# A change to a kernel

A Trainium2 kernel in raw Bass. Each change is traced through the code before it is run; then its result is given, and at the end why.

## The inputs

From the reference program:

~~~python
kernel_name = 'mk_adj_ffn_d2_adj_r2_2b304d'
~~~

The reference program's inputs, by name, type and shape:

~~~text
x: float32 [8192, 128]
adj: int32 [8192, 8192]
L0_gnn_W: float32 [128, 128]
L0_gnn_a: float32 [256, 1]
L0_ffn_W_gat: float32 [128, 16]
L0_ffn_att_src: float32 [4, 4]
L0_ffn_att_dst: float32 [4, 4]
L0_ffn_b_gat: float32 [16]
L0_ffn_ln_gamma: float32 [16]
L0_ffn_ln_beta: float32 [16]
L0_ffn_W1: float32 [4, 128, 256]
L0_ffn_b1: float32 [4, 256]
L0_ffn_W2: float32 [4, 256, 128]
L0_ffn_b2: float32 [4, 128]
L0_ffn_edge_index: int32 [2, 524288]
L1_gnn_W1: float32 [128, 128]
L1_gnn_b1: float32 [128]
L1_gnn_W2: float32 [128, 128]
L1_gnn_Ww: float32 [1, 128]
L1_gnn_bw: float32 [1]
L1_ffn_router_w: float32 [8, 128]
L1_ffn_w1: float32 [8, 341, 128]
L1_ffn_w2: float32 [8, 128, 341]
L1_ffn_w3: float32 [8, 341, 128]
~~~

## The kernel

This version passes the check below. Parts that the changes do not touch are left out, as marked.

~~~python
import math
from contextlib import ExitStack
import concourse.bass as bass
from concourse import mybir
ALU = mybir.AluOpType
ACT = mybir.ActivationFunctionType
AX = mybir.AxisListType
F32 = mybir.dt.float32
BF16 = mybir.dt.bfloat16
I32 = mybir.dt.int32
U16 = mybir.dt.uint16
U8 = mybir.dt.uint8
FP8 = mybir.dt.float8e4
P = 128
BANK = 512
# ... lines 16 to 19 left out
STEEP = 50.0
# ... lines 21 to 30 left out
class Phase:
# ... lines 32 to 41 left out
    def sbuf(self, name, shape, dtype=F32):
        return self.stack.enter_context(self.nc.sbuf_tensor(f"{self.tag}_{name}", shape, dtype))
    def psum(self, name, shape, dtype=F32):
        return self.stack.enter_context(self.nc.psum_tensor(f"{self.tag}_{name}", shape, dtype))
    def sem(self, name):
        sem = self.nc.alloc_semaphore(f"{self.tag}_{name}")
        self.taken.append(sem.num)
        return sem
    def sems(self, *names):
        return [self.sem(n) for n in names]
def norm_rows(nc, dve, step, X, Y, work, small, rsqrt_ready, sqrt_done, width):
    T = X.shape[1]
# ... lines 54 to 64 left out
def make_identity(nc, ident):
    with Phase(nc, "id") as ph:
        zeroed, made = ph.sems("zeroed", "made")
        with nc.Block() as block:
            @block.gpsimd
            def _(pool):
                nc.gpsimd.memset(ident[:], 0.0).then_inc(zeroed, 1)
                pool.wait_ge(zeroed, 1)
                nc.gpsimd.affine_select(out=ident[:], in_=ident[:], compare_op=ALU.not_equal, fill=1.0, base=0,
                                        pattern=[[-1, P]], channel_multiplier=1).then_inc(made, 1)
                pool.wait_ge(made, 1)
def project_l0(nc, ident, x, W, a, H, WD, work, srow, scol, dcol, low, levels):
    N, D = x.shape
    T = N // P
    G = T // 4
    with Phase(nc, "pj0") as ph:
        X = ph.sbuf("X", [P, T, D])
        XT = ph.sbuf("XT", [P, T, D])
        Wt = ph.sbuf("W", [P, D])
# ... lines 84 to 90 stand in the diff
        diag = ph.sbuf("diag", [2, 2])
        ones = ph.sbuf("ones", [2, P])
        lev = ph.sbuf("lev", [1, 1])
        ext_ok, ext_turned, diag_ok, all_ok = ph.sems("ext_ok", "ext_turned", "diag_ok", "all_ok")
# ... lines 95 to 101 stand in the diff
            def _(sp):
                sp.dma_start(Wt[:], W).then_inc(w_in, 16)
                sp.dma_start(Wlast[:], W[D - 1:D, :].to_broadcast([P, D])).then_inc(last_in, 16)
# ... lines 105 to 110 left out
            def _(dve):
                step = Chain(dve, dve_step)
                dve.wait_ge(last_in, 16)
# ... lines 114 to 116 left out
                dve.wait_ge(x_in, 64)
                norm_rows(nc, dve, step, X, H, work, small, var_ok, sqrt_ok, D)
                nc.vector.tensor_copy(small[:, 2, 0:1], small[:, 1, 0:1]).then_inc(xn_ok, 1)
# ... lines 120 to 127 stand in the diff
                step(nc.vector.memset(H[:, :, D - 1], 1.0))
# ... lines 129 to 134 stand in the diff
                step(nc.vector.tensor_scalar(ext[:, 1:2], ext[:, 1:2], -1.0, None, ALU.mult))
                step(nc.vector.memset(ones[:], 1.0))
                dve.sem_inc(ext_ok, 1)
# ... lines 138 to 142 left out
                step(nc.vector.tensor_scalar(low[:], ext[:, 0:1], -REACH, None, ALU.add))
                step(nc.vector.tensor_tensor(lev[:], ext[0:1, 0:1], ext[0:1, 1:2], ALU.add))
                step(nc.vector.tensor_scalar(lev[:], lev[:], 1.0, 1.0 / REACH, ALU.add, ALU.mult))
                step(nc.vector.tensor_scalar(lev[:], lev[:], 1.0, float(MOST_LEVELS), ALU.add, ALU.min))
                step(nc.vector.tensor_copy(levels[:], lev[:]))
            @block.scalar
# ... lines 149 to 157 stand in the diff
                nc.tensor.transpose(PS[:, 7, 0:D], Wt[:], ident[:]).then_inc(wt_ok, 1)
                pe.wait_ge(wt_out, 1)
                nc.tensor.matmul(PS[:, 7, 128:130], WT[:], a2[:], start=True, stop=True).then_inc(wa_ok, 1)
                pe.wait_ge(xn_ok, 1)
                pe.wait_ge(wa_out, 1)
                for g in range(G):
                    if g >= 2:
                        pe.wait_ge(xt_out, g - 1)
# ... lines 166 to 178 stand in the diff
                nc.tensor.matmul(PS[:, 7, P:P + 2], ones[:], diag[:], start=True, stop=True).then_inc(all_ok, 1)
def project_edges(nc, ident, x, X, W_gat, att_src, att_dst, XT, tab):
    N, D = x.shape
    T = N // P
    G = T // 4
    HE = W_gat.shape[1]
    NH, NE = att_src.shape
    with Phase(nc, "pj1") as ph:
# ... lines 187 to 193 left out
        PS = ph.psum("ps", [P, 4, BANK])
        x_in, w_in, neg_ok, exp_ok, var_ok, sqrt_ok, dve_step, y_ok = ph.sems(
            "x_in", "w_in", "neg_ok", "exp_ok", "var_ok", "sqrt_ok", "dve_step", "y_ok")
        xt_ok, xt_out, h_ok, tab_ok, tab_out = ph.sems("xt_ok", "xt_out", "h_ok", "tab_ok", "tab_out")
        with nc.Block() as block:
            @block.sync
            def _(sp):
                sp.dma_start(Y[:], x.rearrange("(t p) d -> p t d", p=P)).then_inc(x_in, 16)
                sp.dma_start(Wg[:], W_gat).then_inc(w_in, 16)
                for k, v in enumerate((att_src, att_dst)):
                    sp.dma_start(att[:, k, :], v.rearrange("(o h) e -> o (h e)", o=1).to_broadcast([P, HE])).then_inc(w_in, 16)
# ... lines 205 to 208 left out
            def _(dve):
# ... lines 210 to 217 left out
                for g in range(G):
                    if g % 2:
                        dve.wait_ge(xt_ok, g + 1)
                        nc.vector.tensor_copy(XT[:, 4 * g:4 * g + 4, :], PS[:, g % 2, :].rearrange("p (t d) -> p t d", t=4)).then_inc(xt_out, 1)
                dve.wait_ge(h_ok, 1)
# ... lines 223 to 232 left out
            def _(act):
# ... lines 234 to 237 left out
                for g in range(0, G, 2):
                    act.wait_ge(xt_ok, g + 1)
                    nc.scalar.copy(XT[:, 4 * g:4 * g + 4, :], PS[:, g % 2, :].rearrange("p (t d) -> p t d", t=4)).then_inc(exp_ok, 1)
            @block.tensor
            def _(pe):
                pe.wait_ge(y_ok, 1)
                pe.wait_ge(w_in, 48)
                def turned(g):
                    if g % 2:
                        pe.wait_ge(xt_out, g // 2 + 1)
# ... lines 248 to 254 left out
                for g in range(G):
# ... lines 256 to 259 left out
                    ins.then_inc(xt_ok, 1)
# ... lines 261 to 264 left out
                project(G - 1).then_inc(h_ok, 1)
def split_rows(nc, step, pos, rows_per, inv_rows, neg_rows, gap, q_int, rest, flip, q_out, idx_out):
    step(nc.vector.tensor_scalar(q_int, pos, inv_rows, None, ALU.mult))
    step(nc.vector.scalar_tensor_tensor(out=rest, in0=q_int, scalar=neg_rows, in1=pos, op0=ALU.mult, op1=ALU.add))
    step(nc.vector.scalar_tensor_tensor(out=flip, in0=rest, scalar=0.0, in1=q_int, op0=ALU.is_lt, op1=ALU.subtract))
    step(nc.vector.scalar_tensor_tensor(out=q_out, in0=rest, scalar=rows_per, in1=flip, op0=ALU.is_ge, op1=ALU.subtract))
    return nc.vector.scalar_tensor_tensor(out=idx_out, in0=q_out, scalar=gap, in1=pos, op0=ALU.mult, op1=ALU.add)
def sort_edges(nc, ident, edge_index, N, rec, plan, self_idx, self_rec, ctl, endi, endq, cont, repeat):
    E = edge_index.shape[1]
    CE = E // P
# ... lines 275 to 282 left out
    with Phase(nc, "sort") as ph:
# ... lines 284 to 289 left out
        before = ph.sbuf("before", [P, P])
# ... lines 291 to 296 left out
        with Phase(nc, "pack") as pk:
            src = pk.sbuf("src", [P, CE], I32)
            V = pk.sbuf("V", [P, CE])
            plain = pk.sbuf("plain", [P, CE])
            S = [pk.sbuf(f"S{k}", [P, CE], I32) for k in range(2)]
# ... lines 302 to 308 left out
            e_in, made, z_ok, step_p, dve_step, cnt_ok, tot_ok, fill_ok, fill_out = pk.sems(
# ... lines 310 to 522 left out
        with Phase(nc, "place") as pp:
# ... lines 524 to 542 left out
            passed, end_step, plan_ok, plan_out = pp.sems("passed", "end_step", "plan_ok", "plan_out")
# ... lines 544 to 636 left out
def scatter_records(nc, pool, ph, rec, plan, self_idx, self_rec, ctl):
# ... lines 638 to 643 left out
    ahead_in, copied, passed = ph.sem("ahead_in"), ph.sem("part_copied"), ph.sem("scat_passed")
# ... lines 645 to 648 left out
        pool.indirect_dma_start(rec, bass.IndirectOffsetOnAxis(ap=self_idx[:, f:f + 1], axis=0),
                                self_rec[:, f, :], None).then_inc(scat[f], 16)
# ... lines 651 to 678 left out
    T = score.shape[1]
# ... lines 680 to 691 left out
def gate_nodes(nc, ident, rec, tab, runs, carry, ctl, endi, endq, cont, repeat, b_gat, ln_gamma, ln_beta, gates):
    N, TW = tab.shape
# ... lines 694 to 697 left out
    S = NH + HE
# ... lines 699 to 703 left out
    with Phase(nc, "gat") as ph:
        state = ph.sbuf("state", [P, W])
        lastd = ph.sbuf("lastd", [P, 1])
        with Phase(nc, "runs") as pr:
# ... lines 708 to 723 left out
            passed, fill_ok, fill_out = pr.sems("passed", "fill_ok", "fill_out")
# ... lines 725 to 728 left out
            with nc.Block() as block:
# ... lines 730 to 765 left out
                def _(dve):
# ... lines 767 to 782 left out
                    with dve.Fori(0, pairs) as i:
                        step = LoopSteps(dve, dve_step, START + i * (2 * STEPS))
                        now = step.now
# ... lines 786 to 829 left out
                def _(act):
                    pairs = act.value_load(ctl[0:1, 1:2], min_val=1, max_val=LMAX // (2 * CK) - 1)
                    stored = act.snap(pairs * 16 + 1)
# ... lines 833 to 843 left out
        CE = ph.sbuf("CE", [P, NF, 2 * S])
        with Phase(nc, "carry") as pc:
            ends = pc.sbuf("ends", [P, 3, S])
            turned = pc.sbuf("turned", [S, 3, P])
            pen = pc.sbuf("pen", [S, P])
            MC = pc.sbuf("MC", [S, P + 1])
            VC = pc.sbuf("VC", [S, P + 1])
# ... lines 851 to 855 left out
            with nc.Block() as block:
                @block.vector
                def _(dve):
# ... lines 859 to 879 left out
                    nc.vector.tensor_tensor_scan(VC[:, 1:P + 1], ex[:, 1, :], ex[:, 0, :], 0.0, ALU.mult, ALU.add).then_inc(handed_ok, 1)
# ... lines 881 to 887 left out
                def _(pe):
# ... lines 889 to 894 left out
                    nc.tensor.transpose(PS[:, 1, S:2 * S], VC[:, 0:P], ident[0:S, 0:S]).then_inc(back_ok, 1)
# ... lines 896 to 901 left out
                def _(pool):
                    for f in range(NF):
                        pool.indirect_dma_start(RE[:, f, :], None, runs, bass.IndirectOffsetOnAxis(ap=endi[:, f:f + 1], axis=0)).then_inc(run_in, 16)
                    pool.wait_ge(carry_out, 16)
                    for f in range(NF):
                        pool.indirect_dma_start(CE[:, f, :], None, carry, bass.IndirectOffsetOnAxis(ap=endq[:, f:f + 1], axis=0)).then_inc(carry_in, 16)
                    pool.wait_ge(run_in, 16 * NF)
                    pool.wait_ge(carry_in, 16 * NF)
        with Phase(nc, "node") as pn:
# ... lines 911 to 928 left out
            par_in, dve_step, ex_ok, exp_ok, var_ok, sqrt_ok, top_ok, top_exp, gates_ok, gates_out = pn.sems(
                "par_in", "dve_step", "ex_ok", "exp_ok", "var_ok", "sqrt_ok", "top_ok", "top_exp", "gates_ok", "gates_out")
            with nc.Block() as block:
                @block.sync
                def _(sp):
                    for k, v in enumerate((b_gat, ln_gamma, ln_beta)):
                        sp.dma_start(par[:, k, :], v.rearrange("(o c) -> o c", o=1).to_broadcast([P, HE])).then_inc(par_in, 16)
                    sp.dma_start(lastrow[:], tab[N - 1:N, :].to_broadcast([P, TW])).then_inc(same_in, 16)
# ... lines 937 to 941 left out
                def _(dve):
# ... lines 943 to 947 left out
                    def row(k):
                        return par[:, k, :].unsqueeze(1).to_broadcast([P, NF, HE])
# ... lines 950 to 1001 left out
class LoopSteps:
# ... lines 1003 to 1008 left out
    def now(self, ins):
        self.eng.wait_ge(self.sem, self(ins))
def attend_leaky(nc, adj, adjT, H, WD, srow, scol, dcol, low, levels, prop, ident, beside):
    D = prop.shape[2]
    T = prop.shape[1] - 4
    N = T * P
    D1 = D + 1
    RT = 4
    R = RT * P
    NB = N // R
# ... lines 1019 to 1037 stand in the diff
        enough = ph.sbuf("enough", [P, T + RT])
        todo = ph.sbuf("todo", [P, T + RT])
        agg = ph.sbuf("agg", [P, R])
        res = ph.sbuf("res", [P, RT, D1])
        st = ph.sbuf("st", [P, 3, RT])
# ... lines 1043 to 1062 stand in the diff
            with eng.Fori(0, n) as l:
                if level_start is not None:
                    level_start(l)
                with eng.Fori(0, NB) as i:
                    body(l, i, l * NB + i, l * (NB + 1) + i)
                if level_end is not None:
                    level_end(l)
            return n
        with nc.Block() as block:
            @block.gpsimd
            def _(pool):
# ... lines 1074 to 1086 stand in the diff
                    act.wait_ge(ev_ok, l + 1)
                    nc.scalar.activation(flat[:], flat[:], ACT.Exp, scale=0.01)
# ... lines 1089 to 1125 stand in the diff
                for b in range(NAT):
                    act.sem_inc(stored[b], 16)
                n = nested(act, level_start, body, lambda l: lift(l * NB + NB, l * (NB + 1) + NB))
                all_stored = act.snap(n * (16 * NB * C // NAT) + 16)
                for b in range(NAT):
                    act.wait_ge(stored[b], all_stored)
                    act.sem_inc(passed, 1)
            @block.vector
            def _(dve):
                def level_start(l):
                    step = LoopSteps(dve, dve_step, START + l * (AT_LEVEL + (NB + 1) * IN_BODY))
                    step.now(nc.vector.tensor_scalar(ev[:], dcol[:], low[:, 0:1], REACH, ALU.subtract, ALU.min))
                    step.now(nc.vector.tensor_scalar(fe[:, 0, :], ev[:], -FLAT, None, ALU.max))
                    step.now(nc.vector.tensor_tensor(flat[:], fe[:, 0, :], fe[:, 1, :], ALU.subtract))
                    step.now(nc.vector.tensor_copy(fe[:, 1, :], fe[:, 0, :]))
                    dve.sem_inc(ev_ok, 1)
                    step.now(nc.vector.tensor_scalar(enough[:, RT:], scol[:], low[:, 0:1], STEEP, ALU.add, ALU.is_ge))
                    step(nc.vector.tensor_scalar(enough[:, RT:], enough[:, RT:], 0.5 * math.exp(0.99 * STEEP), 5e-7, ALU.mult, ALU.max))
# ... lines 1144 to 1150 stand in the diff
                    dve.wait_ge(projected, e + 2)
                    step.now(nc.vector.tensor_copy(res[:].rearrange("p (b s) c -> p b s c", b=2), RES[:, :, :, 0:D1]))
                    dve.sem_inc(res_out, 1)
                    step(nc.vector.tensor_scalar(st[:, 1, :], res[:, :, D], 1e-30, None, ALU.max))
                    step.now(nc.vector.tensor_tensor(st[:, 0, :], res[:, :, D], enough[:, rows], ALU.is_gt))
                    step.now(nc.vector.tensor_tensor(st[:, 0, :], st[:, 0, :], todo[:, rows], ALU.mult))
                    step(nc.vector.tensor_tensor(todo[:, rows], todo[:, rows], st[:, 0, :], ALU.subtract))
                    step.now(nc.vector.reciprocal(st[:, 2, :], st[:, 1, :]))
# ... lines 1159 to 1187 stand in the diff
                    finish(step, l * (NB + 1) + NB, slice(T, T + RT))
                    nc.vector.tensor_scalar(low[:], low[:], -REACH, None, ALU.add).then_inc(low_ok, 1)
                    dve.wait_ge(low_ok, l + 1)
# ... lines 1191 to 1197 stand in the diff
                dve.sem_inc(res_out, 1)
                nc.vector.memset(fe[:], 0.0)
                step = LoopSteps(dve, dve_step)
                step(nc.vector.memset(todo[:], 1.0))
                step.now(nc.vector.memset(prop[:], 0.0))
                dve.wait_ge(sum_ok, 1)
                nc.vector.tensor_scalar(agg[:, 0:P], OUT[:, 0:P], 1.0 / N, None, ALU.mult).then_inc(sum_out, 1)
                dve.wait_ge(mean_ok, 1)
                nc.vector.tensor_copy(mean[:], RES[:, 0, 0, 0:D]).then_inc(mean_out, 1)
                n = nested(dve, level_start, body, level_end)
                with dve.Fori(0, T) as t:
                    row = prop[:, bass.ds(t + RT, 1), :].rearrange("p a d -> p (a d)")
# ... lines 1210 to 1231 stand in the diff
                    for t in range(RT):
# ... lines 1233 to 1248 stand in the diff
                    ins = nc.tensor.matmul(OUT[:, 0:P], H[:, k, :], one[:], start=(k == 0), stop=(k == T - 1))
                ins.then_inc(sum_ok, 1)
# ... lines 1251 to 1260 stand in the diff
    G = T // 4
    HID = W1.shape[0]
    with Phase(nc, "pj2") as ph:
# ... lines 1264 to 1267 left out
        bias = ph.sbuf("bias", [P, 3])
        c12 = ph.sbuf("c12", [D, 2])
        small = ph.sbuf("small", [P, 3, T])
        scol = ph.sbuf("scol", [P, T])
# ... lines 1272 to 1276 left out
        PS = ph.psum("ps", [P, 5, BANK])
        w_in, rep_ok, c_ok, c_out, var_ok, sqrt_ok, dve_step, h_ok, t_ok, t_out, d_ok = ph.sems(
            "w_in", "rep_ok", "c_ok", "c_out", "var_ok", "sqrt_ok", "dve_step", "h_ok", "t_ok", "t_out", "d_ok")
        ext_ok, turned_ok, diag_ok, all_ok, u_ok = ph.sems("ext_ok", "turned_ok", "diag_ok", "all_ok", "u_ok")
        with nc.Block() as block:
            @block.sync
            def _(sp):
# ... lines 1284 to 1286 left out
                sp.dma_start(bias[:, 0:1], b1.rearrange("(h o) -> h o", o=1)).then_inc(w_in, 16)
                sp.dma_start(bias[:, 1:2], bw.rearrange("(o c) -> o c", o=1).to_broadcast([P, 1])).then_inc(w_in, 16)
            @block.vector
            def _(dve):
                step = Chain(dve, dve_step)
                dve.wait_ge(w_in, 80)
                nc.vector.tensor_copy(wrep[:], wcol[:].to_broadcast([HID, P])).then_inc(rep_ok, 1)
# ... lines 1294 to 1297 left out
                dve.sem_inc(h_ok, 1)
                for g in range(G):
                    dve.wait_ge(t_ok, g + 1)
                    if g >= 2:
                        dve.wait_ge(d_ok, g - 1)
                    nc.vector.tensor_copy(FT[g % 2][:], PS[:, g % 2, :].rearrange("p (t d) -> p t d", d=D)).then_inc(t_out, 1)
                dve.wait_ge(d_ok, G)
# ... lines 1305 to 1332 left out
            def _(pe):
# ... lines 1334 to 1336 left out
                nc.tensor.matmul(PS[:, 3, 2:3], wrep[:], bias[:, 0:1], start=True, stop=True).then_inc(c_ok, 1)
                pe.wait_ge(c_out, 1)
                pe.wait_ge(h_ok, 1)
                for g in range(G + 1):
# ... lines 1341 to 1346 left out
                    if g:
# ... lines 1348 to 1351 left out
                        ins.then_inc(d_ok, 1)
# ... lines 1353 to 1356 left out
def attend_levels(nc, adjT, F, row_w, dcol, low, levels, prop, anyrow, ident):
    T, D = F.shape[1], F.shape[2]
    N = T * P
    D1 = D + 1
    QT = adjT.shape[3] // P
    JB = 8
    C = T // JB
    NQ = T // QT
    HQ = T // 4
    NBUF = 4
    GB = 2
    assert NQ % GB == 0 and C % NBUF == 0
    with Phase(nc, "at1") as ph:
# ... lines 1370 to 1376 left out
        OUT = ph.psum("out", [P, GB, QT, BANK])
        used, fin, dve_step, ev_ok, exp_ok, left_ok, part_ok, split_ok, passed = ph.sems(
            "used", "fin", "dve_step", "ev_ok", "exp_ok", "left_ok", "part_ok", "split_ok", "passed")
        in_b = [ph.sem(f"in{b}") for b in range(NBUF)]
# ... lines 1381 to 1383 left out
        def nested(eng, level_start, body):
            n = eng.value_load(levels[0:1, 0:1], min_val=1, max_val=MOST_LEVELS)
            with eng.Fori(0, n) as l:
                if level_start is not None:
                    level_start(l)
                with eng.Fori(0, NQ // GB) as i:
                    body(l, i, l * (NQ // GB) + i)
        with nc.Block() as block:
            @block.sync
            def _(sp):
                def body(l, i, q):
                    for g in range(GB):
                        for c in range(C):
                            k = g * C + c
                            sp.wait_ge(used, q * (GB * C) + k + 1)
                            sp.sem_inc(passed, 1)
                            sp.dma_start(MB[c % NBUF][:], adjT[i * GB + g, :, c * JB:(c + 1) * JB, :]).then_inc(in_b[c % NBUF], 16)
                nested(sp, None, body)
            @block.tensor
            def _(pe):
                def body(l, i, q):
                    for g in range(GB):
                        for c in range(C):
                            k = g * C + c
                            pe.wait_ge(in_b[c % NBUF], q * (16 * GB * C // NBUF) + 16 * (k // NBUF + 1))
                            pe.sem_inc(passed, 1)
                            if c == 0:
                                for x in range(QT):
                                    pe.wait_ge(fin, q * (GB * QT) + g * QT + x + 1)
                                pe.sem_inc(passed, 1)
# ... lines 1414 to 1419 left out
                        pe.sem_inc(passed, 1)
                pe.sem_inc(used, NBUF)
                nested(pe, lambda l: (pe.wait_ge(split_ok, l + 1), pe.sem_inc(passed, 1)), body)
            @block.scalar
            def _(act):
                def level_start(l):
                    act.wait_ge(ev_ok, l + 1)
                    nc.scalar.activation(ev[:], ev[:], ACT.Exp).then_inc(exp_ok, 1)
                    for h in range(4):
                        for k in range(2):
                            act.wait_ge(left_ok, l * 8 + 2 * h + k + 1)
                            nc.scalar.activation(parts[:, h * HQ:(h + 1) * HQ, k, :], left[h % 2][:], ACT.Copy).then_inc(part_ok, 1)
# ... lines 1432 to 1435 left out
            def _(dve):
                def level_start(l):
                    step = LoopSteps(dve, dve_step, START + l * (AT_LEVEL + NQ // GB * IN_BODY))
                    step.now(nc.vector.tensor_scalar(ev[:], dcol[:], low[:, 0:1], LEVEL, ALU.subtract, ALU.min))
                    step.now(nc.vector.tensor_scalar(low[:], low[:], -LEVEL, None, ALU.add))
                    dve.sem_inc(ev_ok, 1)
                    dve.wait_ge(exp_ok, l + 1)
                    step.now(nc.vector.tensor_scalar(ev[:], ev[:], 1.0 / BYTE_ONE, None, ALU.mult))
                    for h in range(4):
                        ts = slice(h * HQ, (h + 1) * HQ)
                        e = ev[:, ts]
                        step(nc.vector.tensor_copy(left[h % 2][:, :, D], e))
                        step.now(nc.vector.tensor_tensor(left[h % 2][:, :, 0:D], F[:, ts, :], e.unsqueeze(2).to_broadcast([P, HQ, D]), ALU.mult))
                        for k in range(2):
                            dve.sem_inc(left_ok, 1)
                            dve.wait_ge(part_ok, l * 8 + 2 * h + k + 1)
                            step.now(nc.vector.tensor_tensor(left[h % 2][:], left[h % 2][:], parts[:, ts, k, :], ALU.subtract))
                        ins = nc.vector.tensor_copy(parts[:, ts, 2, :], left[h % 2][:])
                    ins.then_inc(split_ok, 1)
                def finish(step, i, q, g, x):
# ... lines 1456 to 1467 left out
                    row = prop[:, t, :].rearrange("p a d -> p (a d)")
                    step.now(nc.vector.scalar_tensor_tensor(out=row, in0=res[:, 1, 0:D], scalar=st[:, 3:4], in1=row, op0=ALU.mult, op1=ALU.add))
                def body(l, i, q):
# ... lines 1471 to 1481 left out
def route_l1(nc, ident, X, F, anyrow, router_w, w1, w2, w3, XT, G, up, gate, down):
    T, D = X.shape[1], X.shape[2]
# ... lines 1484 to 1487 left out
    with Phase(nc, "rt") as ph:
# ... lines 1489 to 1499 left out
        PS = ph.psum("ps", [P, 7, BANK])
        w_in, var_ok, sqrt_ok, dve_step, y_ok, t_ok, t_out, l_ok, ex_ok, exp_ok = ph.sems(
            "w_in", "var_ok", "sqrt_ok", "dve_step", "y_ok", "t_ok", "t_out", "l_ok", "ex_ok", "exp_ok")
        r_ok, r_out, turned, up_out, gate_out, down_out = ph.sems("r_ok", "r_out", "turned", "up_out", "gate_out", "down_out")
# ... lines 1504 to 1589 left out
def experts(nc, tag, X, XT, G, hidden, up, down, gate=None, b1=None, b2=None, gates=None, out=None):
    T, D = X.shape[1], X.shape[2]
# ... lines 1592 to 1598 left out
    with Phase(nc, tag) as ph:
# ... lines 1600 to 1606 left out
        in_ok, one_ok, h_ok, silu_ok, hid_ok, y_ok, y_used, x_out = ph.sems(
# ... lines 1608 to 1610 left out
        with nc.Block() as block:
# ... lines 1612 to 1625 left out
            def _(pe):
                def hidden_part(g, e, k):
# ... lines 1628 to 1633 left out
                    ins.then_inc(h_ok, 1)
# ... lines 1635 to 1659 left out
            def _(act):
                if gate is None:
                    act.dma_start(G[:], gates.rearrange("(t p) e -> p t e", p=P)).then_inc(gates_in, 16)
                    act.wait_ge(in_ok, 16 * n_in)
                with act.Fori(0, NG) as g:
                    for e in range(NE):
                        for k, (o, n) in enumerate(parts):
                            u = e * K + k
                            act.wait_ge(h_ok, g * U + u + 1)
                            if gate is None:
                                nc.scalar.activation(HH[e % 2][k][0:n, :], HP[0:n, u % 2, 0, :], ACT.Gelu,
                                                     bias=b1col[0:n, e, k:k + 1]).then_inc(hid_ok, 1)
# ... lines 1672 to 1674 left out
            def _(dve):
# ... lines 1676 to 1680 left out
                def add(g, e, gx, ex):
# ... lines 1682 to 1684 left out
                    for q in range(GT):
                        t = bass.ds(gx * GT + q, 1)
                        xt = X[:, t, :].rearrange("p a d -> p (a d)")
                        ins = nc.vector.scalar_tensor_tensor(out=xt, in0=YP[:, ex % 2, q * D:(q + 1) * D],
# ... lines 1689 to 1715 left out
def graph_network(nc, x, adj, L0_gnn_W, L0_gnn_a, L0_ffn_W_gat, L0_ffn_att_src, L0_ffn_att_dst, L0_ffn_b_gat,
# ... lines 1717 to 1719 left out
    N, D = x.shape
    T = N // P
# ... lines 1722 to 1725 left out
    LMAX = (-(-(L0_ffn_edge_index.shape[1] + N) // (P * CHUNK)) + 1) * CHUNK
    def dram(name, shape, dtype=F32):
        return nc.dram_tensor(name, shape, dtype).ap()
    adjT = dram("adjT", (T // 4, P, T, 4 * P), U8)
    rec = dram("rec", (P * LMAX, 2), I32)
    plan = dram("plan", (P, L0_ffn_edge_index.shape[1] // P + 16, 3), I32)
    tab = dram("tab", (N, HE + 2 * NH))
# ... lines 1733 to 1738 stand in the diff
        repeat = top.sbuf("repeat", [P, T])
        endi = top.sbuf("endi", [P, T], I32)
        endq = top.sbuf("endq", [P, T], I32)
        cont = top.sbuf("cont", [P, T])
# ... lines 1743 to 1745 left out
        sort_edges(nc, ident, L0_ffn_edge_index, N, rec, plan, self_idx, self_rec, ctl, endi, endq, cont, repeat)
        wide = top.sbuf("X", [P, T + 4, D])
        X = wide[:, 4:, :]
# ... lines 1749 to 1755 stand in the diff
            levels = ph.sbuf("levels", [1, 1], I32)
            project_l0(nc, ident, x, L0_gnn_W, L0_gnn_a, H, WD, X, srow, scol, dcol, low, levels)
            attend_leaky(nc, adj, adjT, H, WD, srow, scol, dcol, low, levels, wide, ident,
                         beside=lambda pool, at: scatter_records(nc, pool, at, rec, plan, self_idx, self_rec, ctl))
        with Phase(nc, "f0") as ph:
            XT = ph.sbuf("XT", [P, T, D])
# ... lines 1762 to 1764 left out
            G = ph.sbuf("G", [P, T, NE0])
# ... lines 1766 to 1771 left out
        XT = top.sbuf("XT", [P, T, D])
        with Phase(nc, "g1") as ph:
            row_w = ph.sbuf("row_w", [P, T])
            dcol = ph.sbuf("dcol", [P, T])
            low = ph.sbuf("low", [P, 1])
# ... lines 1777 to 1779 left out
        G = top.sbuf("G", [P, T, NE1])
# ... lines 1781 to 1800 left out
~~~

## The check

Each version is built for the chip and then run in the instruction-level simulator with its race detector on. The run must end, and the outputs must be finite and agree with the reference within bounds. A version can fail by a data race, a semaphore race, a deadlock, NaN or inf, wrong values, a read of memory that it has not written, or a refusal by the build. The simulator fills memory that was never written with NaN and refuses most reads of bytes that still belong to an earlier tile. The race detector takes semaphore waits and drains, with what follows from them, as order. Queue order serves between TensorE's matmuls and transposes, except in the row-tile case below; on another engine it does not order a compute instruction's write after an earlier compute instruction's read, whatever the distance. It also counts as data races, when nothing orders them, two engines on one PSUM bank and 32-partition quadrant, reads included; two matmuls from different row tiles of one tiling mode into one bank and quadrant; and two Pool instructions in which different Q7 cores both read or both write the same 16 partitions, the cores being counted from each operand's start partition. A wait on an engine's compute instruction covers its earlier compute instructions. Most reads of SBUF or PSUM bytes last written under another tensor's name are refused, padding included.

## Change 1, to the kernel above

~~~diff
--- before.py
+++ after.py
@@ -84,7 +84,7 @@
         WT = ph.sbuf("WT", [P, D])
         a2 = ph.sbuf("a2", [P, 2])
         wa = ph.sbuf("wa", [P, 2])
-        wd = ph.sbuf("wd", [P, P])
+        srows = ph.sbuf("srows", [T, P])
         small = ph.sbuf("small", [P, 3, T])
         ext = ph.sbuf("ext", [P, 2])
         ext2 = ph.sbuf("ext2", [2, 1])
@@ -95,7 +95,8 @@
         PS = ph.psum("ps", [P, 8, BANK])
         x_in, w_in, var_ok, sqrt_ok, dve_step, xn_ok, wt_ok, wt_out, wa_ok, wa_out = ph.sems(
             "x_in", "w_in", "var_ok", "sqrt_ok", "dve_step", "xn_ok", "wt_ok", "wt_out", "wa_ok", "wa_out")
-        xt_ok, xt_out, d_ok, d_out, last_in = ph.sems("xt_ok", "xt_out", "d_ok", "d_out", "last_in")
+        xt_ok, xt_out, d_ok, last_in = ph.sems("xt_ok", "xt_out", "d_ok", "last_in")
+        scol_ok, s_turned, s_rows, s_out = ph.sems("scol_ok", "s_turned", "s_rows", "s_out")
         Wlast = ph.sbuf("Wlast", [P, D])
         with nc.Block() as block:
             @block.sync
@@ -120,8 +121,7 @@
                 dve.wait_ge(wt_ok, 1)
                 nc.vector.tensor_copy(WT[:], PS[:, 7, 0:D]).then_inc(wt_out, 1)
                 dve.wait_ge(wa_ok, 1)
-                step(nc.vector.tensor_copy(wa[:], PS[:, 7, 128:130]))
-                nc.vector.tensor_copy(wd[:], wa[:, 0:1].to_broadcast([P, P])).then_inc(wa_out, 1)
+                nc.vector.tensor_copy(wa[:], PS[:, 7, 128:130]).then_inc(wa_out, 1)
                 for g in range(G):
                     dve.wait_ge(xt_ok, g + 1)
                     nc.vector.tensor_copy(XT[:, 4 * g:4 * g + 4, :], PS[:, g % 2, :].rearrange("p (t d) -> p t d", t=4)).then_inc(xt_out, 1)
@@ -129,6 +129,7 @@
                 dve.wait_ge(d_ok, G)
                 both = PS[:, 6, 0:2 * T].rearrange("p (t k) -> p t k", k=2)
                 step(nc.vector.tensor_copy(scol[:], both[:, :, 0]))
+                dve.sem_inc(scol_ok, 1)
                 step(nc.vector.tensor_copy(dcol[:], both[:, :, 1]))
                 step(nc.vector.tensor_reduce(ext[:, 0:1], dcol[:], AX.X, ALU.max))
                 step(nc.vector.tensor_reduce(ext[:, 1:2], dcol[:], AX.X, ALU.min))
@@ -149,9 +150,12 @@
             def _(act):
                 act.wait_ge(var_ok, 1)
                 nc.scalar.activation(small[:, 1, :], small[:, 2, :], ACT.Sqrt).then_inc(sqrt_ok, 1)
-                for g in range(G):
-                    act.wait_ge(d_ok, g + 1)
-                    nc.scalar.copy(srow[:, BANK * g:BANK * g + BANK], PS[:, 4 + g % 2, :]).then_inc(d_out, 1)
+                act.wait_ge(s_turned, 1)
+                nc.scalar.copy(srows[:], PS[0:T, 5, 0:P]).then_inc(s_rows, 1)
+                act.wait_ge(s_rows, 1)
+                act.dma_start(srow[0:N, :].rearrange("(t p) o -> t (p o)", p=P), srows[:]).then_inc(s_out, 16)
+                act.dma_start(srow[N:, :].rearrange("(t p) o -> t (p o)", p=P), srows[0:4, :]).then_inc(s_out, 16)
+                act.wait_ge(s_out, 32)
             @block.tensor
             def _(pe):
                 pe.wait_ge(w_in, 48)
@@ -166,13 +170,12 @@
                     for k in range(4):
                         ins = nc.tensor.transpose(PS[:, g % 2, k * P:(k + 1) * P], H[:, 4 * g + k, :], ident[:])
                     ins.then_inc(xt_ok, 1)
-                    if g >= 2:
-                        pe.wait_ge(d_out, g - 1)
                     pe.wait_ge(xt_out, g + 1)
                     for k in range(4):
-                        nc.tensor.matmul(PS[:, 6, 2 * (4 * g + k):2 * (4 * g + k) + 2], XT[:, 4 * g + k, :], wa[:], start=True, stop=True)
-                    ins = nc.tensor.matmul(PS[:, 4 + g % 2, :], wd[:], XT[:, 4 * g:4 * g + 4, :], start=True, stop=True)
+                        ins = nc.tensor.matmul(PS[:, 6, 2 * (4 * g + k):2 * (4 * g + k) + 2], XT[:, 4 * g + k, :], wa[:], start=True, stop=True)
                     ins.then_inc(d_ok, 1)
+                pe.wait_ge(scol_ok, 1)
+                nc.tensor.transpose(PS[0:T, 5, 0:P], scol[:], ident[:]).then_inc(s_turned, 1)
                 pe.wait_ge(ext_ok, 1)
                 nc.tensor.transpose(PS[0:2, 7, 0:P], ext[:], ident[:]).then_inc(ext_turned, 1)
                 pe.wait_ge(diag_ok, 1)
@@ -1019,19 +1022,29 @@
     JB = CW // P
     C = T // JB
     LAG = 3
+    PROJECT = 4
     NBUF = 4
     NAT = 2
-    TURN_BACK = 6
-    assert C % NBUF == 0 and T % 2 == 0
+    V = T // 2
+    VC = JB // 2
+    ON_ACT = (1, 4, 6)
+    assert C % NBUF == 0 and V % 8 == 0
+    def copies(v):
+        act = (v + 1) // 8 * len(ON_ACT) + sum(k <= v % 8 for k in ON_ACT) if (v + 1) % 8 else (v + 1) // 8 * len(ON_ACT)
+        return act, v + 1 - act
+    def copier(v):
+        return 0 if v % 8 in ON_ACT else 1
+    PER_BLOCK = copies(V - 1)
     with Phase(nc, "at0") as ph:
         AD = [ph.sbuf(f"adj{b}", [P, RT, CW], I32) for b in range(NBUF)]
         AT = [ph.sbuf(f"turned{b}", [P, JB, R], U8) for b in range(NAT)]
-        RL = [ph.sbuf(f"rl{b}", [P, R]) for b in range(NBUF)]
-        PT = [ph.sbuf(f"pt{b}", [P, R]) for b in range(NBUF)]
+        RL = [ph.sbuf(f"rl{b}", [P, 2, R]) for b in range(NBUF)]
+        PT = [ph.sbuf(f"pt{b}", [P, 2, R]) for b in range(NBUF)]
         flat = ph.sbuf("flat", [P, T])
         fe = ph.sbuf("fe", [P, 2, T])
         steep = ph.sbuf("steep", [P, T])
         ev = ph.sbuf("ev", [P, T])
+        qs = ph.sbuf("qs", [P, R])
         qraw = ph.sbuf("qraw", [P, R])
         qrow = ph.sbuf("qrow", [P, R])
         less = ph.sbuf("less", [P, 1])
@@ -1043,20 +1056,19 @@
         mean = ph.sbuf("mean", [P, D])
         one = ph.sbuf("one", [P, P])
         identS = ph.sbuf("identS", [P, P], BF16)
-        TP = [ph.psum(f"tp{b}", [P, R]) for b in range(NBUF)]
+        TP = [ph.psum(f"tp{b}", [P, 2, R]) for b in range(2)]
         OUT = ph.psum("out", [P, R])
         RES = ph.psum("resp", [P, 2, 2, 256])
         start_ok, sum_ok, sum_out, mean_ok, mean_out, dve_step, passed = ph.sems(
             "start_ok", "sum_ok", "sum_out", "mean_ok", "mean_out", "dve_step", "passed")
         turned, relud, made, mult, agg_out, projected, res_out, ev_ok, exp_ok, q_ok, q_out = ph.sems(
             "turned", "relud", "made", "mult", "agg_out", "projected", "res_out", "ev_ok", "exp_ok", "q_ok", "q_out")
-        h_ok, low_ok = ph.sems("h_ok", "low_ok")
+        h_ok, low_ok, s_in = ph.sems("h_ok", "low_ok", "s_in")
         copied = [ph.sem("copied_act"), ph.sem("copied_dve")]
         in_b = [ph.sem(f"in{b}") for b in range(NBUF)]
         stored = [ph.sem(f"stored{b}") for b in range(NAT)]
         adj_t = adj.rearrange("(q t p) (c w) -> q c t p w", p=P, t=RT, w=CW)
         bits = [AD[b][:].rearrange("p t w -> p (t w)").bitcast(FP8).rearrange("p (t w k) -> p t w k", t=RT, k=4) for b in range(NBUF)]
-        RAHEAD = 2
         START, AT_LEVEL, IN_BODY = 2, 8, 9
         def nested(eng, level_start, body, level_end):
             n = eng.value_load(levels[0:1, 0:1], min_val=1, max_val=MOST_LEVELS)
@@ -1074,13 +1086,23 @@
                 beside(pool, ph)
             @block.sync
             def _(sp):
+                def row(i):
+                    return srow[bass.ds(i * R, R), :].rearrange("(o c) k -> o (c k)", o=1).to_broadcast([P, R])
+                def level_start(l):
+                    sp.wait_ge(q_ok, l * (NB + 1) + 1)
+                    sp.sem_inc(passed, 1)
+                    sp.dma_start(qs[:], row(0)).then_inc(s_in, 16)
                 def body(l, i, q, e):
                     for c in range(C):
-                        sp.wait_ge(turned, q * T + (c + 1) * JB)
+                        sp.wait_ge(turned, q * V + (c + 1) * VC)
                         sp.sem_inc(passed, 1)
                         for t in range(RT):
                             sp.dma_start(AD[c % NBUF][:, t, :], adj_t[i, c, t]).then_inc(in_b[c % NBUF], 16)
-                nested(sp, None, body, None)
+                        if c == 0:
+                            sp.wait_ge(q_ok, e + 2)
+                            sp.sem_inc(passed, 1)
+                            sp.dma_start(qs[:], row(i + 1)).then_inc(s_in, 16)
+                nested(sp, level_start, body, None)
             @block.scalar
             def _(act):
                 def level_start(l):
@@ -1089,37 +1111,38 @@
                     nc.scalar.activation(steep[:], ev[:], ACT.Exp, scale=0.99).then_inc(exp_ok, 1)
                     act.wait_ge(q_ok, l * (NB + 1) + 1)
                     nc.scalar.activation(qrow[:], qraw[:], ACT.Exp, scale=0.99).then_inc(q_out, 1)
-                def relu(q, e, u):
-                    act.wait_ge(made, q * T + u + 1)
-                    if u == 0:
+                def relu(q, e, v):
+                    act.wait_ge(made, q * V + v + 1)
+                    if v == 0:
                         act.wait_ge(q_out, e + 1)
-                    nc.scalar.activation(RL[u % NBUF][:], qrow[:], ACT.Relu, bias=less[:], scale=steep[:, u:u + 1]).then_inc(relud, 1)
-                def copy(q, u):
-                    c = u // JB
-                    if u % JB == 0:
-                        act.wait_ge(stored[c % NAT], q * (16 * C // NAT) + 16 * (c // NAT) + 16)
-                    act.wait_ge(turned, q * T + u + 1 + NBUF * JB)
-                    nc.scalar.copy(AT[c % NAT][:, u % JB, :], TP[u % NBUF][:]).then_inc(copied[0], 1)
+                    for k in range(2):
+                        u = 2 * v + k
+                        ins = nc.scalar.activation(RL[v % NBUF][:, k, :], qrow[:], ACT.Relu, bias=less[:], scale=steep[:, u:u + 1])
+                    ins.then_inc(relud, 1)
+                def copy(q, v):
+                    c = v // VC
+                    act.wait_ge(stored[c % NAT], q * (16 * C // NAT) + 16 * (c // NAT) + 16)
+                    act.wait_ge(turned, q * V + v + 1 + NBUF * VC)
+                    nc.scalar.copy(AT[c % NAT][:, 2 * (v % VC):2 * (v % VC) + 2, :], TP[v % 2][:]).then_inc(copied[0], 1)
                 def store(i, q, c):
                     for x in range(2):
-                        act.wait_ge(copied[x], q * (T // 2) + (c + 1) * (JB // 2) + 2)
+                        act.wait_ge(copied[x], q * PER_BLOCK[x] + copies((c + 1) * VC - 1)[x] + 1)
                     act.dma_start(adjT[i, :, c * JB:(c + 1) * JB, :], AT[c % NAT][:]).then_inc(stored[c % NAT], 16)
                 def lift(q, e):
-                    act.wait_ge(mult, q * T + NBUF)
+                    act.wait_ge(mult, q * V + NBUF)
                     act.wait_ge(projected, e + 1)
                     nc.scalar.copy(agg[:], OUT[:]).then_inc(agg_out, 1)
                 def body(l, i, q, e):
-                    for u in range(T + RAHEAD):
-                        if u < T:
-                            relu(q, e, u)
-                        if u == RAHEAD:
+                    for v in range(V):
+                        relu(q, e, v)
+                        if v == 0:
                             lift(q, e)
-                        if u >= RAHEAD and (u - RAHEAD) % 2 == 0:
-                            copy(q, u - RAHEAD)
-                        if u % JB == RAHEAD + 3 and u > JB:
-                            store(i, q, u // JB - 1)
-                    act.wait_ge(q_ok, e + 2)
-                    act.wait_ge(relud, q * T + T)
+                        if v and copier(v - 1) == 0:
+                            copy(q, v - 1)
+                        if v % VC == 2 and v > VC:
+                            store(i, q, v // VC - 1)
+                    act.wait_ge(q_ok, e + 3)
+                    act.wait_ge(relud, q * V + V)
                     nc.scalar.activation(qrow[:], qraw[:], ACT.Exp, scale=0.99).then_inc(q_out, 1)
                     store(i, q, C - 1)
                 act.sem_inc(projected, 1)
@@ -1144,7 +1167,8 @@
                     dve.wait_ge(exp_ok, l + 1)
                     step.now(nc.vector.tensor_tensor(H[:], H[:], flat[:].unsqueeze(2).to_broadcast([P, T, D]), ALU.mult))
                     dve.sem_inc(h_ok, 1)
-                    step.now(nc.vector.tensor_scalar(qraw[:], srow[:, 0:R], low[:, 0:1], STEEP, ALU.add, ALU.min))
+                    dve.wait_ge(s_in, l * (16 * (NB + 1)) + 16)
+                    step.now(nc.vector.tensor_scalar(qraw[:], qs[:], low[:, 0:1], STEEP, ALU.add, ALU.min))
                     dve.sem_inc(q_ok, 1)
                     dve.sem_inc(passed, 1)
                 def finish(step, e, rows):
@@ -1159,29 +1183,32 @@
                     step.now(nc.vector.tensor_tensor(st[:, 2, :], st[:, 2, :], st[:, 0, :], ALU.mult))
                     step.now(nc.vector.tensor_tensor(res[:, :, 0:D], res[:, :, 0:D], st[:, 2, :].unsqueeze(2).to_broadcast([P, RT, D]), ALU.mult))
                     step.now(nc.vector.tensor_tensor(prop[:, rows, :], prop[:, rows, :], res[:, :, 0:D], ALU.add))
-                def copy(q, u):
-                    c = u // JB
-                    if u % JB == 1:
-                        dve.wait_ge(stored[c % NAT], q * (16 * C // NAT) + 16 * (c // NAT) + 16)
-                    dve.wait_ge(turned, q * T + u + 1 + NBUF * JB)
-                    nc.vector.tensor_copy(AT[c % NAT][:, u % JB, :], TP[u % NBUF][:]).then_inc(copied[1], 1)
-                def weigh(q, u):
-                    dve.wait_ge(copied[u % 2], q * (T // 2) + u // 2 + 3)
-                    dve.wait_ge(relud, q * T + u + 1)
-                    dve.wait_ge(mult, q * T + u + 1)
-                    nc.vector.scalar_tensor_tensor(out=PT[u % NBUF][:], in0=RL[u % NBUF][:], scalar=1.0, in1=AT[u // JB % NAT][:, u % JB, :],
+                def copy(q, v):
+                    c = v // VC
+                    dve.wait_ge(stored[c % NAT], q * (16 * C // NAT) + 16 * (c // NAT) + 16)
+                    dve.wait_ge(turned, q * V + v + 1 + NBUF * VC)
+                    nc.vector.tensor_copy(AT[c % NAT][:, 2 * (v % VC):2 * (v % VC) + 2, :], TP[v % 2][:]).then_inc(copied[1], 1)
+                def weigh(q, v):
+                    x = copier(v)
+                    dve.wait_ge(copied[x], q * PER_BLOCK[x] + copies(v)[x] + 1)
+                    dve.wait_ge(relud, q * V + v + 1)
+                    dve.wait_ge(mult, q * V + v + 1)
+                    nc.vector.scalar_tensor_tensor(out=PT[v % NBUF][:], in0=RL[v % NBUF][:], scalar=1.0,
+                                                   in1=AT[v // VC % NAT][:, 2 * (v % VC):2 * (v % VC) + 2, :],
                                                    op0=ALU.add, op1=ALU.mult).then_inc(made, 1)
                 def body(l, i, q, e):
                     step = LoopSteps(dve, dve_step, START + AT_LEVEL + l * (AT_LEVEL + (NB + 1) * IN_BODY) + i * IN_BODY)
-                    for u in range(T):
-                        if u % 2 == 0:
-                            copy(q, u + 1)
-                        weigh(q, u)
-                        if u == TURN_BACK + 4:
+                    copy(q, 0)
+                    for v in range(V):
+                        if v + 1 < V and copier(v + 1) == 1:
+                            copy(q, v + 1)
+                        weigh(q, v)
+                        if v == PROJECT + 3:
                             finish(step, e, bass.ds(i * RT, RT))
-                        if u == T // 2:
+                        if v == V // 2:
                             dve.wait_ge(q_out, e + 1)
-                            nc.vector.tensor_scalar(qraw[:], srow[:, bass.ds(i * R + R, R)], low[:, 0:1], STEEP, ALU.add, ALU.min).then_inc(q_ok, 1)
+                            dve.wait_ge(s_in, e * 16 + 32)
+                            nc.vector.tensor_scalar(qraw[:], qs[:], low[:, 0:1], STEEP, ALU.add, ALU.min).then_inc(q_ok, 1)
                     assert step.n == IN_BODY, step.n
                 def level_end(l):
                     step = LoopSteps(dve, dve_step, START + AT_LEVEL + l * (AT_LEVEL + (NB + 1) * IN_BODY) + NB * IN_BODY)
@@ -1191,7 +1218,6 @@
                 nc.vector.memset(one[:], 1.0)
                 nc.vector.memset(less[:], -1.0)
                 nc.vector.memset(OUT[:], 0.0)
-                nc.vector.memset(srow[:, N:N + R], 0.0)
                 nc.vector.memset(enough[:, 0:RT], 0.0)
                 nc.vector.tensor_scalar(identS[:], ident[:], 1.0 / BYTE_ONE, None, ALU.mult).then_inc(start_ok, 1)
                 dve.sem_inc(made, NBUF)
@@ -1210,22 +1236,27 @@
                     nc.vector.scalar_tensor_tensor(out=row, in0=mean[:], scalar=todo[:, bass.ds(t + RT, 1)], in1=row, op0=ALU.mult, op1=ALU.add)
             @block.tensor
             def _(pe):
-                def room(q, u):
-                    c = u // JB
-                    if u % JB == 0:
+                def room(q, v):
+                    c = v // VC
+                    if v % VC == 0:
                         pe.wait_ge(in_b[c % NBUF], q * (64 * C // NBUF) + 64 * (c // NBUF) + 64)
-                    pe.wait_ge(copied[u % 2], q * (T // 2) + u // 2 + 1)
-                def turn(u):
-                    c = u // JB
-                    for t in range(RT):
-                        o = (u % JB) * P
-                        ins = nc.tensor.matmul(TP[u % NBUF][:, t * P:(t + 1) * P], bits[c % NBUF][:, t, o:o + P, 0], identS[:], start=True, stop=True)
+                    x = copier((v - 2) % V)
+                    pe.wait_ge(copied[x], q * PER_BLOCK[x] + (copies(v - 2)[x] if v >= 2 else copies(V + v - 2)[x] - PER_BLOCK[x]) + 1)
+                def turn(v):
+                    c = v // VC
+                    for k in range(2):
+                        for t in range(RT):
+                            o = (2 * v + k) % JB * P
+                            ins = nc.tensor.matmul(TP[v % 2][:, k, t * P:(t + 1) * P], bits[c % NBUF][:, t, o:o + P, 0], identS[:], start=True, stop=True)
                     ins.then_inc(turned, 1)
-                def multiply(q, e, u):
-                    if u == 0:
+                def multiply(q, e, v):
+                    if v == 0:
                         pe.wait_ge(agg_out, e + 1)
-                    pe.wait_ge(made, q * T + u + 1 + NBUF)
-                    nc.tensor.matmul(OUT[:], H[:, u, :], PT[u % NBUF][:], start=(u == 0), stop=(u == T - 1)).then_inc(mult, 1)
+                    pe.wait_ge(made, q * V + v + 1 + NBUF)
+                    for k in range(2):
+                        u = 2 * v + k
+                        ins = nc.tensor.matmul(OUT[:], H[:, u, :], PT[v % NBUF][:, k, :], start=(u == 0), stop=(u == T - 1))
+                    ins.then_inc(mult, 1)
                 def project(e):
                     pe.wait_ge(agg_out, e + 1)
                     pe.wait_ge(res_out, e + 1)
@@ -1233,16 +1264,16 @@
                         ins = nc.tensor.matmul(RES[:, t // 2, t % 2, 0:D1], agg[:, t * P:(t + 1) * P], WD[:], start=True, stop=True)
                     ins.then_inc(projected, 1)
                 def body(l, i, q, e):
-                    for u in range(T + LAG):
-                        if u < T:
-                            room(q, u)
-                        if u >= LAG:
-                            multiply(q, e, u - LAG)
+                    for v in range(V + LAG):
+                        if v < V:
+                            room(q, v)
+                        if v >= LAG:
+                            multiply(q, e, v - LAG)
                         else:
                             pe.sem_inc(passed, 1)
-                        if u < T:
-                            turn(u)
-                        if u == TURN_BACK:
+                        if v < V:
+                            turn(v)
+                        if v == PROJECT:
                             project(e)
                 pe.wait_ge(start_ok, 1)
                 for k in range(T):
@@ -1251,10 +1282,10 @@
                 pe.wait_ge(sum_out, 1)
                 nc.tensor.matmul(RES[:, 0, 0, 0:D], agg[:, 0:P], WD[:, 0:D], start=True, stop=True).then_inc(mean_ok, 1)
                 pe.wait_ge(mean_out, 1)
-                pe.sem_inc(turned, NBUF * JB)
+                pe.sem_inc(turned, NBUF * VC)
                 pe.sem_inc(mult, NBUF)
                 for x in range(2):
-                    pe.sem_inc(copied[x], 2)
+                    pe.sem_inc(copied[x], 1)
                 nested(pe, lambda l: (pe.wait_ge(h_ok, l + 1), pe.sem_inc(passed, 1)), body, lambda l: project(l * (NB + 1) + NB))
 def project_l1(nc, X, H, work, row_w, dcol, low, levels, ident, W1, b1, W2, Ww, bw):
     T, D = X.shape[1], X.shape[2]
@@ -1733,6 +1764,7 @@
     runs = dram("runs", (P * LMAX, 2 * NH + HE))
     carry = dram("carry", (P, 2 * (NH + HE)))
     gates0 = dram("gates0", (N, NE0))
+    srow = dram("srow", (N + 4 * P, 1))
     with Phase(nc, "top") as top:
         ident = top.sbuf("ident", [P, P])
         ctl = top.sbuf("ctl", [1, 4], I32)
@@ -1749,7 +1781,6 @@
         with Phase(nc, "g0") as ph:
             H = ph.sbuf("H", [P, T, D])
             WD = ph.sbuf("WD", [P, D + 1])
-            srow = ph.sbuf("srow", [P, N + 4 * P])
             scol = ph.sbuf("scol", [P, T])
             dcol = ph.sbuf("dcol", [P, T])
             low = ph.sbuf("low", [P, 1])
~~~

### Trace

1. Hunks in order.
- project_l0 tiles: `wd` goes, `srows` [T, P] comes.
- project_l0 semaphores: `d_out` goes; `scol_ok, s_turned, s_rows, s_out` come.
- project_l0 vector: `wa_out` moves onto the copy of `wa`; `scol_ok` is raised after `scol`.
- project_l0 scalar: one copy of PS bank 5, then two DMAs into `srow`, which is now in DRAM.
- project_l0 tensor: the `wd` matmuls into banks 4 and 5 go; one transpose of `scol` into bank 5 comes.
- attend_leaky constants and tiles: work goes in pairs v (V = T // 2); RL and PT double; `qs` is new; TP becomes 2 tiles of [P, 2, R]; `s_in` is new.
- attend_leaky sync: `level_start` and the body load `qs` from `srow`, gated by `q_ok`.
- attend_leaky scalar: pairs, uneven copy split, and the closing `q_ok` wait goes from e + 2 to e + 3.
- attend_leaky vector: `qraw` is built from `qs` after `s_in`; pairs.
- attend_leaky vector prologue: the memset of `srow`'s tail goes.
- attend_leaky tensor: pairs; prologue increments `turned` by NBUF * VC and each `copied` by 1.
- graph_network: `srow` moves from SBUF to DRAM (N + 4P, 1).

2. project_l0: is `srow` written before it is read? `scol` is copied, `scol_ok` rises, and PE waits for it before `transpose(PS[0:T, 5, 0:P], scol[:], ident[:])`. ACT waits `s_turned`, copies into `srows`, waits `s_rows`, then issues two DMAs on disjoint rows (0..N-1 and N..N+511) and waits `s_out` 32. Both have landed by then, 16 each. The tail rows receive `srows[0:4]`, so they are finite. The `sem_inc` after `step(...)` follows the idiom of `ext_ok`; the body of Chain is left out. DVE reads bank 6 meanwhile while PE writes banks 5 and 7, different banks.

3. The removed `d_out` wait guarded banks 4 and 5 against ACT's copies. Those copies and matmuls are gone, and bank 5 now has one writer and one reader, joined by `s_turned`. Removing `wd` leaves no reader of it in the printed lines.

4. Space. With R = 512 fp32, RL and PT each gain 4 * 2048 bytes, together 16384; `qs` adds 2048, so 18432 per partition. `srow` gave back 4N + 2048. The old store point `u % JB == RAHEAD + 3` with RAHEAD = 2 needs JB of at least 6; C is at least 4. For JB = 8 and C = 4, T = 32 and N = 4096, which returns exactly 18432. PSUM: TP takes 4 banks, OUT 1, RES 2, so 7 of 8. Each matmul writes 128 columns inside one bank.

5. Are the uneven `copied` counts right? Per eight pairs ACT copies 1, 4, 6 and DVE copies 0, 2, 3, 5, 7. `copies(0)` = (0, 1), `copies(1)` = (1, 1), `copies(7)` = (3, 5). `room(0, 0)` uses pair V - 2, residue 6, ACT: `copies(V - 2)[0] - PER_BLOCK[0]` is 0, wait 1, met by the prologue. `room(0, 1)` uses pair V - 1, DVE, wait 1, also met. `room(0, 2)` waits for DVE's copy of pair 0: 0 + 1 + 1 = 2. These counts agree.

6. Could the pair pipeline itself lock? PE at v waits `copied` of v - 2, then `made` of v - 3, then turns v. DVE copies v + 1 before weighing v, needing turn v + 1, which needs `made` of v - 2: earlier on DVE. ACT runs relu v (needs `made` of v - 4), then the copy of v - 1. No cycle shows. With VC = 4, the reuse of an AT slot at v follows turn v, hence weigh v - 3, past the old reader v - 8. `turned` for SP: chunk c needs (c + 1) * VC, and the prologue gives 4 * VC, so `turned` itself admits four chunks from the start.

7. Now `q_ok`. SP at l = 0 runs `sp.wait_ge(q_ok, l * (NB + 1) + 1)`, that is 1, then `sp.dma_start(qs[:], row(0)).then_inc(s_in, 16)`. DVE's `level_start` runs `dve.wait_ge(s_in, l * (16 * (NB + 1)) + 16)`, that is 16, then makes `qraw` and only afterwards `dve.sem_inc(q_ok, 1)`. Who raises `q_ok` from 0 to 1 before that?

8. Every increment of `q_ok` has to be found. In DVE's code there are two: the `sem_inc` in `level_start`, after the `s_in` wait, and the `.then_inc(q_ok, 1)` in the body at v == V // 2, which follows `level_start` in program order. DVE's prologue raises `made` by NBUF and `res_out` by 1, then goes through `sum_ok` and `mean_ok` into `nested`. ACT's prologue raises `projected` and `stored`. PE's raises `turned`, `mult` and `copied`. SP has no prologue; it goes straight to `nested(sp, level_start, body, None)`. Pool runs `beside`, whose signature carries no `q_ok`. With the diff, all lines of these blocks are in view.

9. Is `s_in` raised elsewhere? Only SP's two `qs` DMAs raise it, and the second follows the first in SP's queue, itself behind `q_ok` at e + 2. So SP waits for DVE's `q_ok`, and DVE waits for SP's `s_in`: a cycle in the first level.

10. The other thresholds fit an intended start of 1. SP's e + 2 in body 0 is 2, ACT's closing `q_ok, e + 3` is 3, while the printed increments give 1 after `level_start` and 2 after body 0. Even past the first cycle, the e + 2 wait would meet the same hold: body 0's increment needs `s_in` at `e * 16 + 32`, which needs SP's second load. ACT's `level_start` wait of 1 is unchanged, which suits a count from 0.

11. Does another failure come earlier? DVE reaches `level_start` after the mean is made, PE then waits for `h_ok`, which DVE does raise, and goes on until `in_b`, which SP never feeds: SP's chunk loads come after its stuck `level_start`. No bytes of `qs` are read before the hold, and the project_l0 accesses closed in steps 2 and 3.

12. Forecast: the `q_ok` / `s_in` cycle is certain on every schedule at level 0, ahead of anything in the pair loop. The run should stop with SP and DVE waiting on each other.

Verdict before the run: it deadlocks (chance of passing: 3 in 100).

### Result

The version deadlocked.

~~~text
DeadlockException: Deadlock detected!
simulate(): machine quiescent with 7 timeline(s) still parked — deadlock:
  Core 0: DVE waits for SP, SP waits for DVE.
  The program has branches, so an instruction said to be still to come may never run.
  Core 0: DVE is stuck at I-2456 (TensorScalarPtr, kernel.py:1171): at0_s_in (Sem120) is 0 and must be >= 16. SP I-1794 (DMACopy, kernel.py:1094) would add 16, but comes 1 instruction after I-1793, where SP is stuck; 1 more instruction would add to it.
  Core 0: SP is stuck at I-1793 (EventSemaphore, just before kernel.py:1094): at0_q_ok (Sem116) is 0 and must be >= 1. DVE I-2460 (EventSemaphore, just after kernel.py:1171) would add 1, but comes 2 instructions after I-2456, where DVE is stuck; 1 more instruction would add to it.
  Core 0: ACT is stuck at I-2044 (Activation, kernel.py:1113): at0_q_ok (Sem116) is 0 and must be >= 1. DVE I-2460 (EventSemaphore, just after kernel.py:1171) would add 1, but comes 2 instructions after I-2456, where DVE is stuck; 1 more instruction would add to it.
  Core 0: PE is stuck at I-9153 (FusedRegOps, just before kernel.py:1250): at0_in0 (Sem123) is 0 and must be >= 64. SP I-1814 (DMACopy, kernel.py:1100) would add 16, but comes 7 instructions after I-1793, where SP is stuck; 7 more instructions would add to it.
  Core 0: PL is stuck at I-3627 (EventSemaphore, just before kernel.py:39): barrier_Pool_Activation_PE_DVE_SP_gather (Sem96) is 0 and must be >= 4. ACT I-3618 (Drain) would add 1, but comes 170 instructions after I-2044, where ACT is stuck; 87 more instructions would add to it.
~~~

## Trying a fix

Step 9 found it: DVE at 1171 needs `at0_s_in` 16, SP at 1793 needs `at0_q_ok` 1. DVE's prologue must supply one free-buffer credit, as step 10's thresholds expect; ACT's level-start threshold (1113) must rise to 2, otherwise the credit admits it before `qraw` is written.

~~~diff
--- before.py
+++ after.py
@@ -1110,5 +1110,5 @@
                     nc.scalar.activation(flat[:], flat[:], ACT.Exp, scale=0.01)
                     nc.scalar.activation(steep[:], ev[:], ACT.Exp, scale=0.99).then_inc(exp_ok, 1)
-                    act.wait_ge(q_ok, l * (NB + 1) + 1)
+                    act.wait_ge(q_ok, l * (NB + 1) + 2)
                     nc.scalar.activation(qrow[:], qraw[:], ACT.Exp, scale=0.99).then_inc(q_out, 1)
                 def relu(q, e, v):
@@ -1223,4 +1223,5 @@
                 dve.sem_inc(made, NBUF)
                 dve.sem_inc(res_out, 1)
+                dve.sem_inc(q_ok, 1)
                 nc.vector.memset(fe[:], 0.0)
                 step = LoopSteps(dve, dve_step)
~~~

With the credit, `q_ok` is e + 2 before body i's increment and e + 3 after it, which fits SP's and ACT's body waits. Each load of `qs` follows its last reader, and SP's first load starts at once. ACT's 2 keeps `qraw` ordered at every level. The risk is a fault in the pair pipeline that the deadlock hid; its counts for `copied`, `stored`, `turned` and `mult` agree on a recount. Chance of passing: 88 in 100.

The patched version passed the check.

The run confirms both hunks together on the simulator; neither was tested alone, and the patched version was not run on a chip. The patch cures the fault and gives up nothing of the change. Lowering SP's two `q_ok` thresholds and ACT's closing `e + 3` by one each would fit the code as well (not run). The cause's "SP at 1793" is instruction I-1793, just before kernel.py:1094, while 1171 and 1113 are kernel lines.

## Why change 1 failed

A wait can be met only if the increments it counts do not themselves stand behind it. A buffer handed back and forth must therefore have its empty state allowed for: by a first credit, by a first wait whose threshold is met from the start, or by no wait at all before the first load. That follows from the two waits around `qs`. Before the change `qraw` was made from `srow` in SBUF, so DVE waited for no load there and a count from 0 served.

A chip would hang too: the code's waits cannot be met, and the Trainium skill's page on debugging hangs names unsatisfiable semaphore waits as a usual cause.

The trace in hindsight. Steps 7 to 9 decided it: they asked who raises `q_ok` first and listed every increment. One sentence of step 4 is too wide: the turning matmuls write 128 columns, but the one into `OUT[:]` writes R = 512, a whole bank, and those in `project` write D1 columns of RES; each still stays in one bank, so the count of 7 banks stands. Step 10 leaves open whether the count starts at 1 or at 0. Either fits once all thresholds agree with it; the patched version starts at 1 and raises ACT's level wait with it. Step 11 foresaw PE held at `in_b`. Step 2 leaned on the left-out body of Chain. Step 4's T = 32 was an assumption, although x is printed as [8192, 128], which gives T = 64; step 6's VC = 4 was one too, since the value of `CW` is not printed. The message counts eight instructions that add to `at0_in0`, four per chunk, so two chunks use buffer 0 and C is 8; the old `srow` then gave back more than that step reckoned.

To carry over. When a change puts a load between two engines with a "buffer free" wait and a "data in" wait, list every increment of the free semaphore and check that the wait before the first load is met without any increment that itself needs that load, by a credit or by its threshold. Then recount every other wait on that semaphore.
